# A change to a kernel

A Trainium2 kernel in raw Bass. Each change is traced through the code before it is run; then its result is given, and at the end why.

## The inputs

From the reference program:

~~~python
kernel_name = 'mk_xattn_ffn_d1_seqx_r8_3e4707'
~~~

The reference program's inputs, by name, type and shape:

~~~text
x: float32 [32, 64, 512]
ctx_4096: float32 [32, 64, 512]
pos_BxS2: int32 [32, 64]
mask_BxSxS2_ik0: int32 [32, 64, 64]
L0_xattn_Wq: float32 [512, 4096]
L0_xattn_Wk: float32 [512, 1024]
L0_xattn_Wv: float32 [512, 1024]
L0_xattn_Wo: float32 [4096, 512]
L0_ffn_weight: float32 [512, 512]
L0_ffn_bias: float32 [512]
L0_ffn_gate_w: float32 [8, 512]
L0_ffn_in_channel_scale: float32 [8, 512]
L0_ffn_out_channel_scale: float32 [8, 512]
~~~

## The kernel

This version passes the check below. Parts that the changes do not touch are left out, as marked.

~~~python
import concourse.bass as bass
from concourse import mybir
from contextlib import ExitStack
F32 = mybir.dt.float32
F32R = mybir.dt.float32r
I32 = mybir.dt.int32
ALU = mybir.AluOpType
ACT = mybir.ActivationFunctionType
AX = mybir.AxisListType
def attention_ffn(nc, x, ctx_in, pos, mask, wq, wk, wv, wo, ffn_w, ffn_bias, gate_w, in_scale, out_scale,
                  rope, out):
    B, S, E = x.shape
    D = 128
    H, KVH = wq.shape[1] // D, wk.shape[1] // D
    HG = H // KVH
    NE = gate_w.shape[0]
    MAXPOS = rope.shape[0]
    P = 128
    EC = E // P
    QT = 4
    TILES = B * S // P
    PAIRS = TILES // QT
    BT = PAIRS * P
    SLOTS = QT * KVH
    KQ = 1 + HG
# ... lines 26 to 45 left out
    with stack:
        def sb(name, shape, dt=F32):
            return stack.enter_context(nc.sbuf_tensor(name, shape, dt))
        def sem(name):
            return stack.enter_context(nc.semaphore(name))
        xT_hi, xT_lo = (sb(n, [P, EC, 2 * BT], F32R) for n in ("xT_hi", "xT_lo"))
        cT_hi, cT_lo = (sb(n, [P, EC, 2 * BT], F32R) for n in ("cT_hi", "cT_lo"))
        acc = sb("acc", [P, 2 * PAIRS, E])
# ... lines 54 to 66 left out
        swp = sb("swp", [P, 2, BT])
# ... lines 68 to 85 left out
        sgnT = sb("sgnT", [P, EC, E], F32R)
# ... lines 87 to 92 left out
        xs_hi, xs_lo = sb("xs_hi", [P, E], F32R), sb("xs_lo", [P, E], F32R)
# ... lines 94 to 101 left out
        DUO_BANK, V_BANK, TABLE_BANK = [sc_ps, tr_ps], o_ps[0], o_ps[1]
        OUTPUTS = [o_both, duo_both]
        C_BANK, X_BANK = [aux, sc_ps, tr_ps, o_ps[0]], [chunk[2], o_ps[1], sc_ps, aux]
        ROWS_BANK, SGN_BANK, GATE_BANK = [tr_ps, o_ps[0]], [o_ps[0], sc_ps, tr_ps, aux], o_ps[1]
# ... lines 106 to 115 left out
        at_end = [FfnBuffers(s_stat[:, p, :], s_mv[:, p, :], s_var[:, p:p + 1], s_rstd[:, p:p + 1],
# ... lines 117 to 121 left out
                             (cosT if p < 2 else sinT)[:, bass.ts(p % 2, E)]) for p in range(PAIRS)]
        assert QT % 2 == 0
# ... lines 124 to 126 left out
        raw_in = [sem(f"raw_in{r}") for r in range(RING)]
        x_in, c_in, rows_in, mask_in, res_in = (sem(n) for n in ("x_in", "c_in", "rows_in", "mask_in", "res_in"))
        pos_in, gate_in, fw_in, sc_in, bias_in = (sem(n) for n in ("pos_in", "gate_in", "fw_in", "sc_in", "bias_in"))
        out_done = sem("out_done")
        c_first_in, x_first_in = ([sem(f"{n}{p}") for p in range(PAIRS)] for n in ("c_first_in", "x_first_in"))
        pos_first_ok, rows_first_in, route_ok = sem("pos_first_ok"), sem("rows_first_in"), sem("route_ok")
        waits_passed, ident_ok, zeros_ok, consts = (sem(n) for n in ("waits_passed", "ident_ok", "zeros_ok", "consts"))
        pos1, pos2, gate_tr, gate_ok = (sem(n) for n in ("pos1", "pos2", "gate_tr", "gate_ok"))
        fw_sgn, fw_tr, fw_ok, sc_hi, sc_lo = (sem(n) for n in ("fw_sgn", "fw_tr", "fw_ok", "sc_hi", "sc_lo"))
        wsplit_hi, wsplit_lo = sem("wsplit_hi"), sem("wsplit_lo")
        proj_done, outproj_done = sem("proj_done"), sem("outproj_done")
        cos_done, sin_done, roped = sem("cos_done"), sem("sin_done"), sem("roped")
        vT_ok, v_tr, v_h, v_ok = sem("vT_ok"), sem("v_tr"), sem("v_h"), sem("v_ok")
        scores_done, masked, maxed = sem("scores_done"), sem("masked"), sem("maxed")
        exped, recd, probs_ok = sem("exped"), sem("recd"), sem("probs_ok")
        probs_tr, pT_h, pT_l = sem("probs_tr"), sem("pT_h"), sem("pT_l")
        pv_done, o_hi, o_lo, added, fill_ok = (sem(n) for n in ("pv_done", "o_hi", "o_lo", "added", "fill_ok"))
        pos_ok, rows_tr, rope_ok = sem("pos_ok"), sem("rows_tr"), sem("rope_ok")
        x_st1, x_st2, x_st3, x_st4, xn_ok = (sem(n) for n in ("x_st1", "x_st2", "x_st3", "x_st4", "xn_ok"))
        x_tr, x_hi, x_lo, c_tr, c_hi, c_lo = (sem(n) for n in ("x_tr", "x_hi", "x_lo", "c_tr", "c_hi", "c_lo"))
        f_st1, f_st2, f_st3, f_st4, fn_ok = (sem(n) for n in ("f_st1", "f_st2", "f_st3", "f_st4", "fn_ok"))
        fn_tr, fn_T, lg_done, rm_ok, re_ok, rr_ok = (sem(n) for n in ("fn_tr", "fn_T", "lg_done", "rm_ok", "re_ok", "rr_ok"))
# ... lines 149 to 155 stand in the diff
                self.q, self.g = q, g
                self.U = q * KVH + g
                n = self.U if isinstance(self.U, int) else None
                self.number = n
                self.proj = n is None or n < SLOTS
                self.attn = n is None or 1 <= n <= SLOTS
                self.wo = n is None or n >= 2
                self.first_attn, self.first_proj = n == 1, n == 0
                self.first_wo = n == 2
                self.after_last = n == SLOTS + 1
                self.ffn, self.intake, self.residual = ffn, intake, residual
                self.past_ffn = intake and not residual and not isinstance(g, int)
                side = q % 2
                self.side = side
                self.wo_side = side if not isinstance(g, int) or g >= 2 else 1 - side
                self.new_mask = isinstance(g, int) and g == 0 and (n is None or 0 < n < SLOTS)
# ... lines 172 to 192 stand in the diff
            slot(Slot(q, 1, False, has_intake and not first))
            with eng.Fori(TJ, TJ + PAIRS) as g:
                slot(Slot(q, g, has_ffn, first, has_intake))
            with eng.Fori(TJ + PAIRS, KVH) as g:
                slot(Slot(q, g, False, has_intake and not first))
# ... lines 198 to 214 left out
        def one(tile):
            return slice(tile, tile + 1) if isinstance(tile, int) else bass.ds(tile, 1)
        def span(start, n):
            return slice(start, start + n) if isinstance(start, int) else bass.ds(start, n)
        def row(buffer, tile):
            return buffer[:, one(tile), :].rearrange("p a n -> p (a n)")
        def row_of(dram, t):
            return dram[bass.ds(t, 1)].rearrange("a p n -> (a p) n")
# ... lines 223 to 236 left out
        def wait_alone(eng, semaphore, count):
            eng.wait_ge(semaphore, count)
            eng.sem_inc(waits_passed, 1)
        @block.sync
        def _(sp):
            def load_x(s, t):
                sp.wait_ge(x_tr, t)
                if s.past_ffn:
                    sp.wait_ge(fn_tr, s.q * PAIRS)
                sp.dma_start(x_tile[:, :], row_of(x_t, t)).then_inc(x_in, 16)
            def load_c(s, t):
                sp.wait_ge(c_tr, t)
                if s.past_ffn:
                    sp.wait_ge(xs_l, s.q * PAIRS)
                sp.dma_start(c_tile[:, :], row_of(ctx_t, t)).then_inc(c_in, 16)
            def load_weights(s):
                for n, c in enumerate(loads_of(s)):
                    if s.intake and n == 2:
                        load_c(s, jobs_of(s)[0][0])
                    r, _ = ring_use(s, n)
# ... lines 257 to 260 left out
                    if not (s.first_proj and n < RING):
                        sp.wait_ge(wsplit_lo, split_count(s, n) - RING)
                    if c < PROJ:
# ... lines 264 to 266 left out
                        sp.dma_start(raw[:, r, :].rearrange("p (c n) -> p c n", n=P), src).then_inc(raw_in[r], 16)
                    else:
                        sp.dma_start(raw[:, r, :], wo[bass.ts(grp * HG + (c - PROJ), D), :]).then_inc(raw_in[r], 16)
                    if s.first_proj and n == 0:
                        for p in range(2):
                            sp.dma_start(acc[:, p, :], row_of(x_t, p)).then_inc(x_first_in[p], 16)
                if s.first_proj:
                    load_constants()
            def load_mask(q):
                for h in range(2):
                    sp.dma_start(msk[h * S:(h + 1) * S, :, :].rearrange("s n (b t) -> s n b t", b=2),
                                 mask_t[bass.ds(q * PAIRS, PAIRS)].rearrange("n s b t -> s n b t")).then_inc(mask_in, 16)
            def load_constants():
                sp.dma_start(fw, ffn_w.rearrange("(c p) n -> p c n", p=P)).then_inc(fw_in, 16)
                load_mask(0)
                sp.wait_ge(zeros_ok, 4)
                sp.dma_start(gate_raw[0:NE, :], gate_w).then_inc(gate_in, 16)
                for k in range(3):
                    sp.dma_start(in_raw[32 * k:32 * k + NE, :], in_scale).then_inc(sc_in, 16)
                    sp.dma_start(out_raw[32 * k:32 * k + NE, :], out_scale).then_inc(sc_in, 16)
                sp.dma_start(bias_b[:, :], ffn_bias.rearrange("(a n) -> a n", a=1).to_broadcast([P, E])).then_inc(bias_in, 16)
            def slot(s):
# ... lines 289 to 292 left out
                if s.number == 1:
                    sp.wait_ge(gate_tr, 1)
                if s.new_mask:
                    sp.wait_ge(masked, s.U * DUOS)
                    load_mask(s.q)
                if s.number == SLOTS:
                    for h in range(HG):
                        r, _ = ring_use(s, h)
                        sp.wait_ge(wsplit_lo, split_count(s, h) - RING)
# ... lines 302 to 308 stand in the diff
                return nc.gpsimd.indirect_dma_start(dst, None, rope, bass.IndirectOffsetOnAxis(ap=positions, axis=0))
            nc.gpsimd.memset(ident[:, :], 0.0).then_inc(ident_ok, 1)
            pool.wait_ge(ident_ok, 1)
            nc.gpsimd.affine_select(out=ident[:, :], in_=ident[:, :], compare_op=ALU.not_equal, fill=1.0,
# ... lines 313 to 316 left out
            def split_lo(s, n):
                c, (r, _) = loads_of(s)[n], ring_use(s, n)
# ... lines 319 to 324 left out
                nc.gpsimd.tensor_tensor(lo, raw[:, r, :], hi.bitcast(F32), ALU.subtract).then_inc(wsplit_lo, 1)
            def rope_sum(s, j):
                pool.wait_ge(sin_done, s.U * KQ + j + 1)
                pool.wait_ge(cos_done, s.U * KQ + j + 1)
                dst, by_batch = rope_out(j)
                nc.gpsimd.tensor_tensor(dst, dst, by_batch(swp[:, j % 2, :]), ALU.add).then_inc(roped, 1)
# ... lines 331 to 336 left out
            def f_root(f, b):
                pool.wait_ge(f_st3, f + 1)
                nc.gpsimd.tensor_tensor(b.rstd, b.var, half[:, 0:1], ALU.pow).then_inc(f_st4, 1)
            def add_bias(f, place):
                pool.wait_ge(fn_ok, f + 1)
                nc.gpsimd.tensor_tensor(row(acc, place), row(acc, place), bias_b[:, :], ALU.add).then_inc(biased, 1)
            def xs_lo_split(f, b):
                pool.wait_ge(xs_h, f + 1)
                nc.gpsimd.tensor_tensor(b.xs_lo, b.tile_T, b.xs_hi.bitcast(F32), ALU.subtract).then_inc(xs_l, 1)
            def add_residual(f, place, b):
                wait_alone(pool, y_mul, f + 1)
                nc.gpsimd.tensor_tensor(b.y, b.y, row(acc, place), ALU.add).then_inc(y_ok, 1)
# ... lines 349 to 357 left out
            def slot(s):
# ... lines 359 to 364 left out
                if s.ffn:
                    f_root(f[0], in_slot)
# ... lines 367 to 369 left out
                if s.ffn:
                    add_bias(*f)
# ... lines 372 to 379 left out
                if s.ffn:
                    xs_lo_split(f[0], in_slot)
# ... lines 382 to 387 left out
                if s.ffn:
                    add_residual(*f, in_slot)
                if s.number == 1:
                    pool.wait_ge(bias_in, 16)
                if s.new_mask:
                    wait_alone(pool, exped, s.U * DUOS)
                    nc.gpsimd.memset(scores[:, :, :], MASKED).then_inc(fill_ok, 1)
# ... lines 395 to 417 stand in the diff
                for p in range(PAIRS):
                    gather_rows(rows_first[:, p, :], pos_first[:, p:p + 1]).then_inc(rows_first_in, 16)
                split_lo(first, 0)
                split_lo(first, 1)
                pool.wait_ge(consts, 1)
                pool.wait_ge(x_st3, PAIRS)
                nc.gpsimd.tensor_tensor(s_rstd[:, :], s_var[:, :], half[:, :], ALU.pow).then_inc(x_st4, PAIRS)
                split_lo(first, 2)
# ... lines 426 to 432 stand in the diff
                return nc.scalar.activation(dst, src, ACT.Copy)
            def scaled(dst, src):
                return nc.scalar.activation(dst, src, ACT.Copy, scale=ROOT_SCALE)
            def split_hi(s, n):
# ... lines 437 to 443 left out
                elif s.proj:
# ... lines 445 to 455 left out
            def exp_duo(s, d, part=range(8)):
# ... lines 457 to 460 left out
                for k in part:
                    last = nc.scalar.activation(probs[:, d, bass.ts(k, S)], scores[:, 2 * d + k // 4, bass.ts(k % 4, S)], ACT.Exp,
                                                bias=neg_max[:, d, k:k + 1], accum_out=ssum[:, d, k:k + 1])
                if 7 in part:
                    last.then_inc(exped, 1)
# ... lines 466 to 471 left out
            def out_hi(s, p):
                act.wait_ge(pv_done, (s.U - 1) * DUOS + p // 2 + 1)
                if not s.first_attn:
                    act.wait_ge(outproj_done, (s.U - 2) * PAIRS + p + 1)
                copy(oT_hi[:, p, :, :].rearrange("p h (b s) -> p b h s", b=2), heads_of_o(p)).then_inc(o_hi, 1)
# ... lines 477 to 481 left out
            def c_split(t, place):
                act.wait_ge(c_tr, t + 1)
                copy(cT_hi[:, :, span(place * P, P)], by_chunk(aux)).then_inc(c_hi, 1)
            def rope_tables(t, place):
                act.wait_ge(rows_tr, t + 1)
                scaled(cosT[:, span(place * P, P)], TABLE_BANK[:, 0:P])
                scaled(sinT[:, span(place * P, P)], TABLE_BANK[:, P:2 * P]).then_inc(rope_ok, 1)
            def x_split(t, place):
                act.wait_ge(x_tr, t + 1)
                copy(xT_hi[:, :, span(place * P, P)], by_chunk(aux)).then_inc(x_hi, 1)
            def f_transposed(f, b):
                act.wait_ge(fn_tr, f + 1)
                copy(b.tile_T, b.bank).then_inc(fn_T, 1)
            def router_exp(f, b):
                act.wait_ge(rm_ok, f + 1)
                nc.scalar.activation(b.rexp, b.bank[:, 0:NE], ACT.Exp, bias=b.rmax, accum_out=b.rsum).then_inc(re_ok, 1)
            def route_hi(f, b):
                act.wait_ge(rt_tr, f + 1)
                copy(b.routeT, b.bank[:, 0:P]).then_inc(rt_hi, 1)
            def xs_split(f, b):
                act.wait_ge(xs_ok, f + 1)
                copy(b.xs_hi, b.tile_T).then_inc(xs_h, 1)
            def out_scales(f, b):
                act.wait_ge(osc_done, f + 1)
                if b is in_slot:
# ... lines 507 to 513 stand in the diff
            def attend_last(s):
                for n in range(HG):
                    split_hi(s, n)
                v_in_rows(s)
# ... lines 518 to 521 left out
                out_hi(s, 0)
                out_hi(s, 1)
                pT_hi_split(s, 1)
            def first_attention(s):
# ... lines 526 to 539 left out
                for p in range(PAIRS):
                    out_hi(s, p)
# ... lines 542 to 556 left out
            def slot(s):
# ... lines 558 to 583 left out
                if s.ffn:
                    router_exp(f[0], in_slot)
# ... lines 586 to 588 left out
                if s.attn:
                    out_hi(s, 0)
                    out_hi(s, 1)
                if s.ffn:
                    route_hi(f[0], in_slot)
                if s.proj:
                    split_hi(s, 5)
                if s.attn:
                    out_hi(s, 2)
                    out_hi(s, 3)
# ... lines 599 to 601 left out
                if s.ffn:
                    xs_split(f[0], in_slot)
# ... lines 604 to 606 left out
                if s.ffn:
                    out_scales(f[0], in_slot)
                if s.proj:
                    v_out(s)
                if s.ffn:
# ... lines 612 to 625 stand in the diff
                for c in range(EC):
                    act.wait_ge(fw_tr, c + 1)
                    copy(sgnT[:, c, :], SGN_BANK[c][:, :]).then_inc(fw_ok, 1)
            def first_quarter():
                for p in range(PAIRS):
                    act.wait_ge(c_tr, p + 1)
                    copy(cT_hi[:, :, bass.ts(p, P)], by_chunk(C_BANK[p])).then_inc(c_hi, 1)
# ... lines 633 to 636 left out
                for p in range(PAIRS):
                    act.wait_ge(x_tr, p + 1)
                    copy(xT_hi[:, :, bass.ts(p, P)], by_chunk(X_BANK[p])).then_inc(x_hi, 1)
                for i in range(PAIRS // 2):
                    act.wait_ge(rows_tr, 2 * i + 2)
                    scaled(cosT[:, bass.ts(i, 2 * P)], ROWS_BANK[i][:, 0:2 * P])
                    scaled(sinT[:, bass.ts(i, 2 * P)], ROWS_BANK[i][:, 2 * P:4 * P]).then_inc(rope_ok, 2)
            nc.scalar.dma_start(pos_i[:, :], pos.rearrange("(n b) s -> (b s) n", b=2),
                                allow_slow_non_contiguous=True).then_inc(pos_in, 16)
            for p in (2, 3):
                nc.scalar.dma_start(c_first[:, p, :], row_of(ctx_t, p)).then_inc(c_first_in[p], 16)
            for p in (2, 3):
                nc.scalar.dma_start(acc[:, p, :], row_of(x_t, p)).then_inc(x_first_in[p], 16)
# ... lines 650 to 656 stand in the diff
            def lo_of(dst, src, hi):
                return nc.vector.tensor_tensor(dst, src, hi.bitcast(F32), ALU.subtract)
            def add_out(s, p):
                dve.wait_ge(outproj_done, (s.U - 2) * PAIRS + p + 1)
                a = row(acc, s.wo_side * PAIRS + p)
                nc.vector.tensor_tensor(a, chunk[OUT_BANK[p]][:, :], a, ALU.add).then_inc(added, 1)
# ... lines 663 to 690 left out
            def out_lo(s, p):
                dve.wait_ge(o_hi, (s.U - 1) * PAIRS + p // 2 * 2 + 2)
                lo_of(oT_lo[:, p, :, :].rearrange("p h (b s) -> p b h s", b=2), heads_of_o(p),
                      oT_hi[:, p, :, :].rearrange("p h (b s) -> p b h s", b=2)).then_inc(o_lo, 1)
            def rotate(s, j):
# ... lines 696 to 700 left out
                bank = proj_bank(s, j)
# ... lines 702 to 704 left out
                if j >= 2:
                    dve.wait_ge(roped, s.U * KQ + j - 1)
                elif not s.first_proj:
                    dve.wait_ge(roped, s.U * KQ - j)
                for to, of in ((slice(0, D // 2), slice(D // 2, D)), (slice(D // 2, D), slice(0, D // 2))):
                    last = nc.vector.tensor_tensor(swp[to, k, :], bank[of, :], sinT[to, here], ALU.mult)
                last.then_inc(sin_done, 1)
                nc.vector.tensor_tensor(dst, by_batch(bank[:, :]), by_batch(cosT[:, here]), ALU.mult).then_inc(cos_done, 1)
# ... lines 713 to 715 left out
            def tile_stats(src, stat, mv, var, st1, st2, st3, n):
# ... lines 717 to 720 left out
                nc.vector.tensor_scalar(var, mv[:, 1:2], EPS, None, ALU.add).then_inc(st3, 1)
# ... lines 722 to 724 left out
            def x_norm(t):
                dve.wait_ge(x_st4, t + 1)
                nc.vector.tensor_scalar(x_tile[:, :], x_tile[:, :], x_mv[:, 0:1], x_rstd[:, :],
                                        ALU.subtract, ALU.mult).then_inc(xn_ok, 1)
            def c_lo_split(t, place):
                dve.wait_ge(c_hi, t + 1)
                lo_of(cT_lo[:, :, span(place * P, P)], by_chunk(aux), cT_hi[:, :, span(place * P, P)]).then_inc(c_lo, 1)
            def x_lo_split(t, place):
                dve.wait_ge(x_hi, t + 1)
                lo_of(xT_lo[:, :, span(place * P, P)], by_chunk(aux), xT_hi[:, :, span(place * P, P)]).then_inc(x_lo, 1)
            def f_stats(f, place, b):
                tile_stats(row(acc, place), b.stat, b.mv, b.var, f_st1, f_st2, f_st3, f)
            def f_norm(f, place, b):
                dve.wait_ge(f_st4, f + 1)
                nc.vector.tensor_scalar(b.tile, row(acc, place), b.mv[:, 0:1], b.rstd,
                                        ALU.subtract, ALU.mult).then_inc(fn_ok, 1)
            def router_max(f, b):
                dve.wait_ge(lg_done, f + 1)
                nc.vector.tensor_reduce(b.rmax, b.bank[:, 0:NE], AX.X, ALU.max, negate=True).then_inc(rm_ok, 1)
            def routing(f, b):
                dve.wait_ge(re_ok, f + 1)
                nc.vector.reciprocal(b.rrec, b.rsum).then_inc(rr_ok, 1)
                dve.wait_ge(rr_ok, f + 1)
                nc.vector.tensor_scalar(b.route[:, 0:96].rearrange("p (a n) -> p a n", n=32)[:, :, 0:NE],
                                        b.rexp.unsqueeze(1).to_broadcast([P, 3, NE]), b.rrec, None,
                                        ALU.mult).then_inc(rt_ok, 1)
            def route_lo(f, b):
                dve.wait_ge(rt_hi, f + 1)
                lo_of(b.routeT[64:96, :], b.bank[64:96, 0:P], b.routeT[64:96, :]).then_inc(rt_lo, 1)
            def scale_in(f, b):
                dve.wait_ge(isc_done, f + 1)
                nc.vector.tensor_tensor(b.tile_T, b.bank, b.tile_T, ALU.mult).then_inc(xs_ok, 1)
            def finish(f, b):
                dve.wait_ge(f_done, f + 1)
                dve.wait_ge(osc_ok, f + 1)
                nc.vector.tensor_tensor(b.y, b.bank, b.y, ALU.mult).then_inc(y_mul, 1)
# ... lines 761 to 791 left out
            def slot(s):
# ... lines 793 to 800 left out
                if s.ffn:
                    dve.wait_ge(added, s.q * KVH * PAIRS)
# ... lines 803 to 825 left out
                if s.ffn:
                    router_max(f[0], in_slot)
# ... lines 828 to 831 left out
                if s.ffn:
                    routing(f[0], in_slot)
                if s.proj:
                    rotate(s, 1)
                if s.ffn:
                    route_lo(f[0], in_slot)
                if s.attn:
                    out_lo(s, 0)
                    out_lo(s, 1)
                if s.ffn:
                    scale_in(f[0], in_slot)
# ... lines 843 to 845 left out
                if s.attn:
                    out_lo(s, 2)
                    out_lo(s, 3)
                if s.proj:
                    rotate(s, 4)
                if s.ffn:
                    finish(f[0], in_slot)
                if s.first_proj:
# ... lines 854 to 879 stand in the diff
                dve.wait_ge(pos1, 1)
                nc.vector.tensor_scalar(pos_w[:, :], pos_f[:, :], 0.0, float(MAXPOS), ALU.is_lt, ALU.mult).then_inc(pos2, 1)
                dve.wait_ge(pos2, 1)
                nc.vector.tensor_tensor(pos_f[:, :], pos_f[:, :], pos_w[:, :], ALU.add).then_inc(pos1, 1)
# ... lines 884 to 887 left out
            def first_quarter():
                def stats_of(p):
                    dve.wait_ge(x_first_in[p], 16)
                    nc.vector.bn_stats(s_stat[:, p, :], acc[:, p, :]).then_inc(x_st1, 1)
                first_positions()
                for p in range(PAIRS):
                    dve.wait_ge(c_hi, p + 1)
                    here = bass.ts(p, P)
# ... lines 896 to 904 left out
                nc.vector.tensor_scalar(s_var[:, :].unsqueeze(2), s_mv[:, :, 1:2], EPS, None, ALU.add).then_inc(x_st3, PAIRS)
                dve.wait_ge(x_st4, PAIRS)
                for p in range(PAIRS):
                    nc.vector.tensor_scalar(x_first[p][:, :], acc[:, p, :], s_mv[:, p, 0:1], s_rstd[:, p:p + 1],
                                            ALU.subtract, ALU.mult).then_inc(xn_ok, 1)
                for p in range(PAIRS):
                    dve.wait_ge(x_hi, p + 1)
                    here = bass.ts(p, P)
                    lo_of(xT_lo[:, :, here], by_chunk(X_BANK[p]), xT_hi[:, :, here]).then_inc(x_lo, 1)
            def scales_lo():
                dve.wait_ge(sc_hi, 2)
# ... lines 916 to 922 stand in the diff
                return nc.tensor.transpose(dst, src, ident[:, :])
            def transpose_tile(bank, src):
                for c in range(EC):
                    last = transpose(bank[:, bass.ts(c, P)], src[:, bass.ts(c, P)])
                return last
            def split_products(bank, operands):
                last, n = None, len(operands)
                for i, (a_hi, a_lo, b_hi, b_lo) in enumerate(operands):
                    nc.tensor.matmul(bank, a_hi, b_hi, start=i == 0, stop=False)
                    nc.tensor.matmul(bank, a_hi, b_lo, start=False, stop=False)
                    last = nc.tensor.matmul(bank, a_lo, b_hi, start=False, stop=i == n - 1)
                return last
            def out_proj(s, p):
                n = (s.U - 2) * PAIRS + p
                if p == 3:
                    pe.wait_ge(added, n - 2)
                elif s.after_last:
                    pe.wait_ge(added, (s.U - 3) * PAIRS + (4 if p == 0 else p + 1))
                elif p == 0:
                    pe.wait_ge(cos_done, (s.U - 1) * KQ + 3)
                elif p == 1:
                    pe.wait_ge(vT_ok, s.U)
                else:
                    pe.wait_ge(cos_done, (s.U - 1) * KQ + 5)
                if p == 0:
                    pe.wait_ge(wsplit_lo, SLOTS * CH if s.after_last else split_count(s, -1))
                pe.wait_ge(o_lo, n + 1)
                hi, lo = (last_wo_hi, last_wo_lo) if s.after_last else (wo_hi, wo_lo)
                split_products(chunk[OUT_BANK[p]][:, :],
                               [(oT_hi[:, p, h, :], oT_lo[:, p, h, :], hi[:, h, :], lo[:, h, :])
                                for h in range(HG)]).then_inc(outproj_done, 1)
            def v_rows(s):
# ... lines 955 to 957 left out
                for p in range(PAIRS):
                    last = transpose(V_BANK[:, bass.ts(p, D)], vT[:, bass.ts(p, P)])
                last.then_inc(v_tr, 1)
            def scores_of(s, d):
                n = (s.U - 1) * DUOS + d
                pe.wait_ge(roped, s.U * KQ)
                if not s.first_attn:
                    pe.wait_ge(pT_l, n - DUOS + 1)
                for p in (2 * d, 2 * d + 1):
                    for hp in range(HG // 2):
                        for b in range(2):
                            at, place = 2 * p + b, 4 * (p % 2) + 2 * hp + b
                            for a in range(2):
                                queries = slice(at * P + a * S, at * P + (a + 1) * S)
                                last = nc.tensor.matmul(DUO_BANK[d][a * S:(a + 1) * S, bass.ts(place, S)],
                                                        qT[:, hp, queries], kT[:, bass.ts(at, S)], start=True, stop=True)
                last.then_inc(scores_done, 1)
            def probs_T(s, d):
                n = (s.U - 1) * DUOS + d
                pe.wait_ge(probs_ok, n + 1)
                for k in range(4):
                    last = transpose(DUO_BANK[d][:, bass.ts(k, P)], probs[:, d, bass.ts(k, P)])
                last.then_inc(probs_tr, 1)
            def values(s, d):
                n = (s.U - 1) * DUOS + d
                pe.wait_ge(pT_l, n + 1)
                if d == 0:
                    pe.wait_ge(v_ok, s.U)
                    if s.intake:
                        pe.wait_ge(rope_ok, jobs_of(s)[0][0] + 1)
                for i in range(2):
                    for k, (v, probs_of) in enumerate(((v_hi, pT_hi), (v_hi, pT_lo), (v_lo, pT_hi))):
                        for b in range(2):
                            keys = slice(b * S, (b + 1) * S)
                            last = nc.tensor.matmul(OUTPUTS[d][:, b, bass.ts(i, HG * S)], v[keys, 2 * d + i, :], probs_of[keys, d, i, :],
                                                    start=k == 0, stop=k == 2)
                last.then_inc(pv_done, 1)
            def project(s, j):
# ... lines 996 to 1002 left out
                elif j < 3 and s.wo:
                    pe.wait_ge(added, (s.U - 2) * PAIRS + 2 + j)
                elif j == 0:
                    pe.wait_ge(cos_done, (s.U - 1) * KQ + 4)
                elif j == 1:
                    pe.wait_ge(cos_done, s.U * KQ)
                elif j == 2:
                    pe.wait_ge(cos_done, (s.U - 1) * KQ + 3)
                else:
                    pe.wait_ge(cos_done, s.U * KQ + [1, 2, 4][j - 3])
# ... lines 1013 to 1030 left out
            def t_f(f, b):
                pe.wait_ge(fn_ok, f + 1)
                transpose_tile(b.bank, b.tile).then_inc(fn_tr, 1)
            def t_logits(f, b):
                pe.wait_ge(fn_T, f + 1)
                for c in range(EC):
                    last = nc.tensor.matmul(b.bank[:, 0:NE], b.tile_T[:, bass.ts(c, P)], gateT[:, c, :],
                                            start=c == 0, stop=c == EC - 1)
                last.then_inc(lg_done, 1)
            def t_route(f, b):
                pe.wait_ge(rt_ok, f + 1)
                transpose(b.bank[:, 0:P], b.route).then_inc(rt_tr, 1)
            def t_in_scales(f, b):
                pe.wait_ge(rt_lo, f + 1)
                for c in range(EC):
                    last = nc.tensor.matmul(b.bank[:, bass.ts(c, P)], in_sc[:, bass.ts(c, P)], b.routeT,
                                            start=True, stop=True)
                last.then_inc(isc_done, 1)
            def t_out_scales(f, b):
                pe.wait_ge(xs_ok, f + 1)
                nc.tensor.matmul(b.bank, b.routeT, out_sc[:, :], start=True, stop=True).then_inc(osc_done, 1)
            def t_product(f, b):
                pe.wait_ge(osc_ok, f + 1)
                pe.wait_ge(xs_l, f + 1)
                for c in range(EC):
                    nc.tensor.matmul(b.bank, b.xs_hi[:, bass.ts(c, P)], sgnT[:, c, :], start=c == 0, stop=False)
                    last = nc.tensor.matmul(b.bank, b.xs_lo[:, bass.ts(c, P)], sgnT[:, c, :],
                                            start=False, stop=c == EC - 1)
                last.then_inc(f_done, 1)
# ... lines 1060 to 1074 left out
            def first_attention(s):
                project(s, 0)
                pe.wait_ge(gate_ok, 1)
                pe.wait_ge(fw_ok, EC)
# ... lines 1079 to 1091 left out
            def slot(s):
# ... lines 1093 to 1105 left out
                if s.intake:
                    if s.past_ffn:
                        pe.wait_ge(y_mul, s.q * PAIRS)
# ... lines 1109 to 1111 left out
                if s.wo:
                    out_proj(s, 1)
                    out_proj(s, 2)
                    out_proj(s, 3)
# ... lines 1116 to 1123 left out
                if s.ffn:
                    t_logits(f, in_slot)
                if s.proj:
                    project(s, 1)
                if s.attn:
                    values(s, 0)
                    values(s, 1)
                if s.ffn:
                    t_route(f, in_slot)
                if s.proj:
                    project(s, 2)
                if s.ffn:
                    t_in_scales(f, in_slot)
                if s.proj:
                    project(s, 3)
                if s.ffn:
                    t_out_scales(f, in_slot)
                if s.proj:
                    project(s, 4)
                if s.ffn:
# ... lines 1144 to 1157 stand in the diff
            def first_quarter():
                pe.wait_ge(ident_ok, 2)
                idle_products(8)
                for p in range(PAIRS):
# ... lines 1162 to 1164 left out
                project(Slot(0, 0, False, False), 0)
# ... lines 1166 to 1170 left out
                for p in range(PAIRS):
                    bank, i = ROWS_BANK[p // 2], p % 2
                    transpose(bank[:, bass.ts(i, P)], rows_first[:, p, 0:P])
                    transpose(bank[:, bass.ts(2 + i, P)], rows_first[:, p, P:2 * P]).then_inc(rows_tr, 1)
            def ffn_constants():
# ... lines 1176 to 1178 left out
                transpose_tile(GATE_BANK, gate_raw).then_inc(gate_tr, 1)
                pe.wait_ge(fw_sgn, EC)
                for c in range(EC):
                    for o in range(EC):
# ... lines 1183 to 1189 stand in the diff
    import numpy as np
    inv = (1.0 / np.float32(theta) ** (np.arange(0, dim, 2, dtype=np.float32) / np.float32(dim))).astype(np.float32)
    angle = np.arange(positions, dtype=np.float32)[:, None] * inv[None, :]
    c, s = np.cos(angle), np.sin(angle)
# ... lines 1194 to 1207 left out
~~~

## The check

Each version is built for the chip and then run in the instruction-level simulator with its race detector on. The run must end, and the outputs must be finite and agree with the reference within bounds. A version can fail by a data race, a semaphore race, a deadlock, NaN or inf, wrong values, a read of memory that it has not written, or a refusal by the build. The simulator fills memory that was never written with NaN and refuses most reads of bytes that still belong to an earlier tile. The race detector takes semaphore waits and drains, with what follows from them, as order. Queue order serves between TensorE's matmuls and transposes, except in the row-tile case below; on another engine it does not order a compute instruction's write after an earlier compute instruction's read, whatever the distance. It also counts as data races, when nothing orders them, two engines on one PSUM bank and 32-partition quadrant, reads included; two matmuls from different row tiles of one tiling mode into one bank and quadrant; and two Pool instructions in which different Q7 cores both read or both write the same 16 partitions, the cores being counted from each operand's start partition. A wait on an engine's compute instruction covers its earlier compute instructions. Most reads of SBUF or PSUM bytes last written under another tensor's name are refused, padding included.

## Change 1, to the kernel above

~~~diff
--- before.py
+++ after.py
@@ -149,7 +149,7 @@
         rt_ok, rt_tr, rt_hi, rt_lo = (sem(n) for n in ("rt_ok", "rt_tr", "rt_hi", "rt_lo"))
         isc_done, xs_ok, xs_h, xs_l, osc_done, osc_ok = (sem(n) for n in ("isc_done", "xs_ok", "xs_h", "xs_l", "osc_done", "osc_ok"))
         f_done, biased, y_mul, y_ok = (sem(n) for n in ("f_done", "biased", "y_mul", "y_ok"))
-        LAST_STEPS, PRODUCT_STEP = 10, 6
+        xs_l_end, y_ok_end = sem("xs_l_end"), sem("y_ok_end")
         block = stack.enter_context(nc.Block())
         class Slot:
             def __init__(self, q, g, ffn, intake, residual=False):
@@ -172,21 +172,13 @@
         last_attention = Slot(QT, 0, False, False)
         def last_tile(p):
             return TILES - PAIRS + p, PAIRS + p, at_end[p]
-        def run_slots(eng, slot, last_step, newest_first=False):
+        def run_slots(eng, slot, last_tiles):
             quarter(eng, slot, 0, False, True)
             with eng.Fori(1, QT - 1) as q:
                 quarter(eng, slot, q, True, True)
             quarter(eng, slot, QT - 1, True, False)
             slot(last_attention)
-            last_slot = Slot(QT, 1, False, False)
-            for turn in range(PAIRS + LAST_STEPS - 1):
-                tiles = [p for p in range(PAIRS) if 0 <= turn - p < LAST_STEPS]
-                if newest_first or turn < PAIRS:
-                    tiles.reverse()
-                else:
-                    tiles.sort(key=lambda p: turn - p == PRODUCT_STEP)
-                for p in tiles:
-                    last_step(last_slot, turn - p, p)
+            last_tiles(Slot(QT, 1, False, False))
         def quarter(eng, slot, q, has_ffn, has_intake):
             first = isinstance(q, int) and q == 0
             slot(Slot(q, 0, False, has_intake and not first))
@@ -302,7 +294,7 @@
                         sp.dma_start(raw[:, r, :], wo[bass.ts((KVH - 1) * HG + h, D), :]).then_inc(raw_in[r], 16)
             for p in range(2):
                 sp.dma_start(c_first[:, p, :], row_of(ctx_t, p)).then_inc(c_first_in[p], 16)
-            run_slots(sp, slot, lambda s, step, p: None)
+            run_slots(sp, slot, lambda s: None)
         @block.gpsimd
         def _(pool):
             def gather_rows(dst, positions):
@@ -395,23 +387,23 @@
                 if s.number == SLOTS:
                     for n in range(HG):
                         split_lo(s, n)
-            def last_step(s, step, p):
-                f, place, b = last_tile(p)
-                if step == 0 and p == 0:
-                    wait_alone(pool, roped, SLOTS * KQ)
-                    nc.gpsimd.memset(swp[:, 0, :], 0.0).then_inc(route_ok, 1)
-                if step == 0:
-                    f_root(f, b)
-                if step == 4 and p == 0:
-                    pool.wait_ge(fn_ok, TILES)
-                    add_bias(*last_tile(0)[:2])
-                    add_bias(*last_tile(1)[:2])
-                if step == 5:
-                    xs_lo_split(f, b)
-                    if p < 2:
-                        add_bias(*last_tile(p + 2)[:2])
-                if step == 8:
-                    add_residual(f, place, b)
+            def last_tiles(s):
+                f0, f1, f2, f3 = (last_tile(p) for p in range(PAIRS))
+                wait_alone(pool, roped, SLOTS * KQ)
+                nc.gpsimd.memset(swp[:, 0, :], 0.0).then_inc(route_ok, 1)
+                f_root(f0[0], f0[2])
+                add_bias(f0[0], f0[1])
+                f_root(f1[0], f1[2])
+                add_bias(f1[0], f1[1])
+                f_root(f2[0], f2[2])
+                f_root(f3[0], f3[2])
+                xs_lo_split(f0[0], f0[2])
+                xs_lo_split(f1[0], f1[2])
+                add_bias(f2[0], f2[1])
+                add_bias(f3[0], f3[1])
+                add_residual(*f0)
+                add_residual(*f1)
+                add_residual(*f2)
             def first_quarter():
                 first = Slot(0, 0, False, False)
                 wait_alone(pool, pos_first_ok, 1)
@@ -426,7 +418,7 @@
                 wait_alone(pool, rows_tr, PAIRS)
                 nc.gpsimd.memset(scores[:, :, :], MASKED).then_inc(fill_ok, 1)
             first_quarter()
-            run_slots(pool, slot, last_step, newest_first=True)
+            run_slots(pool, slot, last_tiles)
         @block.scalar
         def _(act):
             def copy(dst, src):
@@ -507,7 +499,10 @@
                     act.wait_ge(out_done, 16 * (f + 1))
                 copy(b.y, b.bank).then_inc(osc_ok, 1)
             def store(f, b):
-                act.wait_ge(y_ok, f + 1)
+                if b is at_end[PAIRS - 1]:
+                    act.wait_ge(y_ok_end, 1)
+                else:
+                    act.wait_ge(y_ok, f + 1)
                 nc.scalar.dma_start(row_of(out_t, f), b.y).then_inc(out_done, 16)
             def load_residual(t, place):
                 nc.scalar.dma_start(row(acc, place), row_of(x_t, t)).then_inc(res_in, 16)
@@ -612,14 +607,33 @@
                     store(f[0], in_slot)
                 if s.residual:
                     load_residual(*residual)
-            def last_step(s, step, p):
-                f, _, b = last_tile(p)
-                if step == 0 and p == 1:
-                    out_hi(last_attention, 2)
-                    out_hi(last_attention, 3)
-                piece = [None, f_transposed, router_exp, route_hi, xs_split, out_scales, None, None, None, store][step]
-                if piece:
-                    piece(f, b)
+            def last_tiles(s):
+                tiles = [(f, b) for f, _, b in (last_tile(p) for p in range(PAIRS))]
+                t0, t1, t2, t3 = tiles
+                out_hi(last_attention, 2)
+                out_hi(last_attention, 3)
+                f_transposed(*t0)
+                f_transposed(*t1)
+                f_transposed(*t2)
+                router_exp(*t0)
+                router_exp(*t1)
+                route_hi(*t0)
+                f_transposed(*t3)
+                router_exp(*t2)
+                route_hi(*t1)
+                xs_split(*t0)
+                out_scales(*t0)
+                route_hi(*t2)
+                router_exp(*t3)
+                xs_split(*t1)
+                route_hi(*t3)
+                out_scales(*t1)
+                out_scales(*t2)
+                xs_split(*t2)
+                out_scales(*t3)
+                xs_split(*t3)
+                for f, b in tiles:
+                    store(f, b)
             def ffn_constants():
                 act.wait_ge(gate_tr, 1)
                 copy(gateT[:, :, :], by_chunk(GATE_BANK)[:, :, 0:NE]).then_inc(gate_ok, 1)
@@ -650,7 +664,7 @@
             first_slot = Slot(0, 0, False, False)
             first_quarter()
             act.sem_inc(out_done, 16)
-            run_slots(act, slot, last_step)
+            run_slots(act, slot, last_tiles)
             act.wait_ge(out_done, 16 * (TILES + 1))
         @block.vector
         def _(dve):
@@ -854,26 +868,57 @@
                     scales_lo()
                 if isinstance(s.g, int) and s.g == 1 and s.proj and s.number != 1:
                     wait_alone(dve, res_in, 16 * PAIRS * s.q)
-            def last_step(s, step, p):
-                f, place, b = last_tile(p)
-                if step == 0:
+            def last_tiles(s):
+                t0, t1, t2, t3 = (last_tile(p) for p in range(PAIRS))
+                def add_and_stats(tile, p):
                     add_out(s, p)
                     dve.wait_ge(added, (s.U - 2) * PAIRS + p + 1)
-                    f_stats(f, place, b)
-                    if p == 0:
-                        out_lo(last_attention, 2)
-                        out_lo(last_attention, 3)
-                        dve.wait_ge(route_ok, 1)
-                    f_norm(f, place, b)
-                if step == 2:
-                    router_max(f, b)
-                    routing(f, b)
-                if step == 3:
-                    route_lo(f, b)
-                if step == 4:
-                    scale_in(f, b)
-                if step == 7:
-                    finish(f, b)
+                    f_stats(*tile)
+                def xs_lo_here(tile):
+                    f, _, b = tile
+                    dve.wait_ge(xs_h, f + 1)
+                    nc.vector.tensor_tensor(b.xs_lo, b.tile_T, b.xs_hi.bitcast(F32), ALU.subtract).then_inc(xs_l_end, 1)
+                add_and_stats(t0, 0)
+                out_lo(last_attention, 2)
+                out_lo(last_attention, 3)
+                dve.wait_ge(route_ok, 1)
+                f_norm(*t0)
+                add_and_stats(t1, 1)
+                add_out(s, 2)
+                f_norm(*t1)
+                dve.wait_ge(added, (s.U - 2) * PAIRS + 3)
+                f_stats(*t2)
+                add_out(s, 3)
+                f_norm(*t2)
+                dve.wait_ge(added, (s.U - 2) * PAIRS + 4)
+                f_stats(*t3)
+                router_max(t0[0], t0[2])
+                router_max(t1[0], t1[2])
+                routing(t0[0], t0[2])
+                f_norm(*t3)
+                router_max(t2[0], t2[2])
+                route_lo(t0[0], t0[2])
+                routing(t1[0], t1[2])
+                scale_in(t0[0], t0[2])
+                route_lo(t1[0], t1[2])
+                routing(t2[0], t2[2])
+                router_max(t3[0], t3[2])
+                scale_in(t1[0], t1[2])
+                route_lo(t2[0], t2[2])
+                routing(t3[0], t3[2])
+                scale_in(t2[0], t2[2])
+                route_lo(t3[0], t3[2])
+                scale_in(t3[0], t3[2])
+                finish(t0[0], t0[2])
+                xs_lo_here(t2)
+                finish(t1[0], t1[2])
+                xs_lo_here(t3)
+                finish(t2[0], t2[2])
+                finish(t3[0], t3[2])
+                f, place, b = t3
+                dve.wait_ge(y_mul, f + 1)
+                dve.wait_ge(biased, f + 1)
+                nc.vector.tensor_tensor(b.y, b.y, row(acc, place), ALU.add).then_inc(y_ok_end, 1)
             def first_positions():
                 dve.wait_ge(pos_in, 16)
                 nc.vector.tensor_copy(pos_f[:, :], pos_i[:, :]).then_inc(pos1, 1)
@@ -916,7 +961,7 @@
                 lo_of(in_sc[32:64, :], in_raw[32:64, :], in_sc[32:64, :]).then_inc(sc_lo, 1)
                 lo_of(out_sc[32:64, :], out_raw[32:64, :], out_sc[32:64, :]).then_inc(sc_lo, 1)
             first_quarter()
-            run_slots(dve, slot, last_step)
+            run_slots(dve, slot, last_tiles)
         @block.tensor
         def _(pe):
             def transpose(dst, src):
@@ -1144,14 +1189,54 @@
                     t_product(f, in_slot)
                 if s.proj:
                     project(s, 5)
-            def last_step(s, step, p):
-                f, _, b = last_tile(p)
-                if step == 0:
-                    if p == 1:
-                        values(last_attention, 1)
-                    out_proj(s, p)
-                elif step <= PRODUCT_STEP:
-                    [t_f, t_logits, t_route, t_in_scales, t_out_scales, t_product][step - 1](f, b)
+            def product_hi(f, b):
+                pe.wait_ge(osc_ok, f + 1)
+                pe.wait_ge(xs_h, f + 1)
+                for c in range(EC):
+                    nc.tensor.matmul(b.bank, b.xs_hi[:, bass.ts(c, P)], sgnT[:, c, :], start=c == 0, stop=False)
+            def product_lo(f, b):
+                if f < TILES - 2:
+                    pe.wait_ge(xs_l, f + 1)
+                else:
+                    pe.wait_ge(xs_l_end, f - TILES + 3)
+                for c in range(EC):
+                    last = nc.tensor.matmul(b.bank, b.xs_lo[:, bass.ts(c, P)], sgnT[:, c, :], start=False, stop=c == EC - 1)
+                last.then_inc(f_done, 1)
+            def last_tiles(s):
+                t0, t1, t2, t3 = [(f, b) for f, _, b in (last_tile(p) for p in range(PAIRS))]
+                out_proj(s, 0)
+                values(last_attention, 1)
+                out_proj(s, 1)
+                out_proj(s, 2)
+                out_proj(s, 3)
+                t_f(*t0)
+                t_f(*t1)
+                t_logits(*t0)
+                t_f(*t2)
+                t_logits(*t1)
+                t_logits(*t2)
+                t_route(*t0)
+                t_f(*t3)
+                t_in_scales(*t0)
+                t_route(*t1)
+                t_logits(*t3)
+                t_out_scales(*t0)
+                t_in_scales(*t1)
+                t_route(*t2)
+                product_hi(*t0)
+                t_out_scales(*t1)
+                t_in_scales(*t2)
+                t_route(*t3)
+                product_lo(*t0)
+                t_out_scales(*t2)
+                t_in_scales(*t3)
+                product_hi(*t1)
+                product_lo(*t1)
+                t_out_scales(*t3)
+                product_hi(*t2)
+                product_lo(*t2)
+                product_hi(*t3)
+                product_lo(*t3)
             def idle_products(count):
                 for n in range(count):
                     nc.tensor.matmul(chunk[0][:, bass.ts(n % EC, P)], ident[:, :], ident[:, :], start=True, stop=True)
@@ -1183,7 +1268,7 @@
                         last = transpose(SGN_BANK[c][:, bass.ts(o, P)], fw[:, o, bass.ts(c, P)])
                     last.then_inc(fw_tr, 1)
             first_quarter()
-            run_slots(pe, slot, last_step)
+            run_slots(pe, slot, last_tiles)
 _INS = ["x", "ctx_4096", "pos_BxS2", "mask_BxSxS2_ik0", "L0_xattn_Wq", "L0_xattn_Wk", "L0_xattn_Wv", "L0_xattn_Wo",
         "L0_ffn_weight", "L0_ffn_bias", "L0_ffn_gate_w", "L0_ffn_in_channel_scale", "L0_ffn_out_channel_scale"]
 def rope_table(positions=512, dim=128, theta=10000.0):
~~~

### Trace

1. The hunks, in order.
   - LAST_STEPS and PRODUCT_STEP go; semaphores `xs_l_end` and `y_ok_end` come.
   - `run_slots` calls one `last_tiles` per engine instead of stepping through turns.
   - SP passes a no-op.
   - Pool: a straight list of f_root, add_bias, xs_lo_split (tiles 0, 1) and add_residual (tiles 0 to 2).
   - ACT: `store` of tile 3 waits on `y_ok_end`; a new straight order.
   - DVE: a new order, xs_lo for tiles 2 and 3, and the last residual add.
   - PE: `t_product` is split into `product_hi` and `product_lo`; a new order.
   Buffers are acc rows PAIRS+p and the at_end stat, tile, bank, xs and y; parts of the at_end list are left out.

2. Are semaphore increments still in tile order? Let F = TILES-4. PE issues t_f, t_logits, t_route, t_in_scales, t_out_scales and product_lo each in order 0, 1, 2, 3. ACT does so for f_transposed, router_exp, route_hi, xs_split and out_scales. DVE does so for f_norm, router_max, routing, route_lo, scale_in and finish. Pool's f_root and add_bias are also in order. Each threshold f+1 therefore names its own tile.

3. New counters. `xs_l` gets tiles 0 and 1 from Pool and ends at TILES-2; product_lo waits on it only when `f < TILES - 2`. For f = TILES-2 the wait is `xs_l_end` >= 1, for TILES-1 it is >= 2, and DVE increments in that order. `y_ok` reaches TILES-1 with tile 2, whose store waits for exactly that. Tile 3 takes `y_ok_end` >= 1. Each new semaphore has one incrementing engine, and neither is cleared.

4. Can the start block? Pool reaches root1 after bias0, which needs fn_ok F+1; DVE issues f_norm(0) before stats1. bias1 needs f_norm(1), which comes before stats2. out_proj(3) waits `added` >= n-2, that is base+1, given by add_out(0), DVE's first instruction. out_lo 2 and 3 need out_hi 2 and 3, first on ACT's list, which need values(…,1), issued after out_proj(0). No cycle is found there.

5. Can the middle block? t_route(0) needs routing(0), which needs logits 0 and 1 and exp0; all are earlier. ACT's route_hi(0) precedes f_transposed(3), and PE's t_route(0) precedes t_f(3). DVE's f_norm(3) follows routing(0), available by then. router_max(3) needs t_logits(3), which follows t_route(1), whose routing(1) is earlier on DVE. scale_in(1) needs t_in_scales(1), behind t_out_scales(0), behind scale_in(0). t_route(3) needs exp3, which precedes xs_split(1) on ACT. That closes.

6. Can the end block? product_lo(0) needs Pool's xs_lo0, free after xs_h F+1. t_in_scales(3) needs route_lo(3) and so route_hi(3), which is after xs_split(1) but before out_scales(1); t_route(3) is already issued. product_hi(1) comes after it and needs out_scales(1). t_out_scales(3) needs scale_in(3), before finish(0) on DVE. product_lo(2) needs xs_lo_here(t2), which precedes finish(1); product_lo(1) comes earlier on PE. The list drains.

7. PSUM. Could out_proj(3), now ahead of t_f(0), meet a read of its bank? Its `added` wait covers the add_out(0) read. Within one at_end bank the chain is intact: t_route follows rt_ok, t_in_scales follows rt_lo, t_out_scales follows xs_ok, product_hi follows osc_ok. Between product_hi(0) and product_lo(0) PE writes tiles 1, 2 and 3. The old schedule also kept four tiles in flight; the bank names are in left-out lines. The first `start` is on product_hi's c=0, `stop` on product_lo's last, so a group in its own bank stays whole.

8. New DVE operands. xs_lo_here reads tile_T (own scale_in) and xs_hi (ACT) after `xs_h` f+1; ACT reached xs_split through xs_ok, which covers scale_in. Both operands are SBUF and the form matches Pool's. The Trainium skill makes VectorE legal for SBUF tensor_tensor. The tile 3 residual waits y_mul for its y and `biased` TILES for the acc row that Pool wrote. That one is closed by both waits.

9. Pool's residuals. add_residual(f) reads row(acc, place), which Pool's own add_bias rewrote. Its only wait is `wait_alone(pool, y_mul, f + 1)`. Does y_mul imply that the bias add is finished? For tiles 0 and 1: y_mul follows f_done, then product_lo, then `xs_l`, set by Pool's xs_lo0 or xs_lo1, both issued after bias0 and bias1. A wait on a compute instruction covers its engine's earlier compute instructions, so those rows are ordered.

10. Tile 2: Pool issues xs_lo1, then bias2, bias3, residual0, residual1, residual2. y_mul F+3 comes from finish(t2), which waits f_done F+3 and osc_ok. f_done comes from product_lo(2), which waits `xs_l_end` >= 1, a DVE increment waiting on ACT's xs_h. The last Pool instruction PE waits on is xs_lo1, issued before bias2. DVE waits for `biased` only after finish(t3), thus after y_mul F+3. ACT waits `y_ok` only in the stores, after all its copies; nothing returns from there to this chain. So no wait orders the bias2 write before residual2's read of the same acc row.

11. The old order had that edge: add_bias of tile 2 stood at step 5 of tile 0, and xs_lo_split of tile 2 came later on Pool, so its `xs_l` covered the bias. Moving that split to DVE removed it; only tile 3 got `biased` in return.

12. Does Pool's queue supply the order? Queue order is granted to TensorE alone. The Trainium skill's GPSIMD page says completion does not hold back the next Pool instruction. It puts the stale-read danger in partitions a different core wrote, and here each core rereads its own, so the silicon value is probably right. Three Pool instructions also stand between. The detector, though, takes waits and drains as order. Whether it accepts a read after a distant write on Pool is not stated; the explicit denial covers writes after reads. This is the uncertain part.

13. Weighing. Counters, progress and PSUM chains hold. The one gap is bias2 to residual2 on Pool, present on every schedule since no wait joins them. Values would likely be right, so a failure would be the detector's report of a data race; if it credits the distance, the version passes.

Verdict before the run: it fails with a data race (chance of passing: 42 in 100).

### Result

The version failed with a data race.

~~~text
RaceCondition: Single-core race (core 0)
READ(acc) without proper synchronization with prior op WRITE(acc) which is Pool instruction #583, but this READ is only synchronized with Pool instructions through #582.
Prior Instruction I-1853 :  PL TensorTensor wait:S[fn_ok]>=15 out=[dt.float32@acc_set+3072:[[4096, 128], [1, 512]]] in=[dt.float32@acc_set+3072:[[4096, 128], [1, 512]], dt.float32@bias_b_set:[[512, 128], [1, 512]]] op=AluOpType.add  update:S[biased]++1
Current Instruction I-1864 :  PL TensorTensor out=[dt.float32@sinT_set:[[1024, 128], [1, 512]]] in=[dt.float32@sinT_set:[[1024, 128], [1, 512]], dt.float32@acc_set+3072:[[4096, 128], [1, 512]]] op=AluOpType.add  update:S[y_ok]++1
~~~

## Trying a fix

Step 10 found this fault. Instruction #583 (I-1853, `fn_ok` >= 15) is bias2, writing acc+3072, row PAIRS+2; residual2 (I-1864) is synchronized only through #582. Waiting on Pool for `biased` TILES supplies the missing edge; tiles 0, 1 and 3 already have theirs.

~~~diff
--- before.py
+++ after.py
@@ -404,4 +404,5 @@
                 add_residual(*f0)
                 add_residual(*f1)
+                pool.wait_ge(biased, TILES)
                 add_residual(*f2)
             def first_quarter():
~~~

The wait counts the increments of both bias2 and bias3, so residual2's read follows the write. Both adds stand earlier on Pool and need only `fn_ok`, so the wait cannot block; DVE already waits for the same count before tile 3's residual. The remaining risk is a fault hidden in the final stretch: finish(t3), the last DVE add or a store. Chance of passing: 88 in 100.

The patched version passed the check.

The pass confirms that the added wait gives residual2 the order it lacked; the patched version was not run on a chip. It cures the fault by a real completion wait on Pool. The count is one higher than bias2 alone needs, so the lines give up any overlap of residual2 with an unfinished bias3. The moved splits, the split product and the new order all stay.

## Why change 1 failed

The check's rule decides it: waits and drains, with what follows from them, make order, and queue order is granted between TensorE's matmuls and transposes, except for two from different row tiles of one tiling mode into one bank and quadrant. The message applies this to a read after a write on Pool, with three Pool compute instructions between. Before the change, tile 2's `xs_lo_split` stood after its bias on Pool, so `xs_l` carried the bias through to `y_mul`.

Harm on a chip is unclear. The Trainium skill's GPSIMD page describes stale reads of partitions that a different core wrote; here both operands span 128 partitions, so each core rereads its own.

The trace in hindsight. The trace's verdict was right, and by the real cause. Step 10 decided it by finding that the last Pool instruction behind `y_mul` for tile 2 is the tile 1 split. Step 11 named the lost edge correctly.

The first run settles step 12's doubt: the detector does not credit this read after a write on Pool, with three compute instructions between. Step 12's remark on silicon values was a guess that no run tests.

The patched version's pass also supports steps 4 to 6 on progress in the simulator. Step 7 rested partly on left-out bank names.

To carry over. When an instruction that raises a semaphore moves to another engine, list every earlier access on the old engine that waits on it also covered. Then check that each later conflicting access, on the old engine or another, is still ordered after it by a wait or a drain. Between TensorE's matmuls and transposes queue order serves, except for two from different row tiles of one tiling mode into one bank and quadrant.
